# A change to a kernel

A Trainium2 kernel in raw Bass. Each change is traced through the code before it is run; then its result is given, and at the end why.

## The inputs

From the reference program:

~~~python
kernel_name = 'mk_gnn_resnorm_d4_gnn_r8_a47b42'
~~~

The reference program's inputs, by name, type and shape:

~~~text
x: float32 [6250, 96]
src: int32 [106250]
dst: int32 [106250]
edge_attr_17: float32 [106250, 17]
edge_attr_32: float32 [106250, 32]
L0_gnn_W1_msg: float32 [96, 96]
L0_gnn_W1_edge: float32 [32, 96]
L0_gnn_W1_root: float32 [96, 96]
L0_gnn_b1: float32 [96]
L0_gnn_W2_msg: float32 [96, 96]
L0_gnn_W2_edge: float32 [32, 96]
L0_gnn_W2_root: float32 [96, 96]
L0_gnn_b2: float32 [96]
L1_gnn_W1: float32 [96, 17]
L1_gnn_b1: float32 [96]
L1_gnn_W2: float32 [96, 96]
L1_gnn_b2: float32 [96]
L1_gnn_Ws: float32 [96, 96]
L1_gnn_bs: float32 [96]
L1_gnn_Wn: float32 [96, 96]
L1_gnn_bn: float32 [96]
L3_gnn_weight: float32 [96, 96]
L3_gnn_bias: float32 [96]
~~~

## The kernel

This version passes the check below. Parts that the changes do not touch are left out, as marked.

~~~python
from contextlib import ExitStack
import concourse.bass as bass
from concourse import mybir
F32 = mybir.dt.float32
BF16 = mybir.dt.bfloat16
I32 = mybir.dt.int32
I16 = mybir.dt.int16
ALU = mybir.AluOpType
ACT = mybir.ActivationFunctionType
AX = mybir.AxisListType
N, E, D = 6250, 106250, 96
DE32 = 32
COPIES = (0, 64, 96)
PART_AT = (0, 64, 96)
P = 128
QT = 4
Q = QT * P
CT = 4 * QT
CHUNK = CT * P
PAIRS = -(-E // (2 * CHUNK))
EP = PAIRS * 2 * CHUNK
# ... lines 22 to 25 left out
GROUPS = 10
GPAIRS = GROUPS // 2
NT = GT * GROUPS
NP = NT * P
GN = GT * P
GF = GT * D
# ... lines 32 to 61 left out
WIDE = 104
BAND_BLOCKS = 4
BAND = BAND_BLOCKS * P
# ... lines 65 to 90 left out
def gnn_kernel(nc, x_nodes, x_t, src_t, dst_t, dst_now, dst_before, ea17_t, ea32_t, ea17_rows, ea32_rows,
               w_l0_msg1, w_l0_root1, w_l0_edge1, w_l0_msg2, w_l0_root2, w_l0_edge2,
# ... lines 93 to 110 left out
        at = RUN * (KEY_COPY * c + 1) - 2 * ROW_EDGES * c
# ... lines 112 to 124 left out
    with ctx:
        def sb(name, shape, dt=F32, at=None):
            return (at or ctx).enter_context(nc.sbuf_tensor(name, shape, dt))
        def sem(name, at=None):
            return (at or ctx).enter_context(nc.semaphore(name))
# ... lines 130 to 157 left out
        roots = sb("roots", [P, 3, NT])
        dis, inn, outn = norms[:, 0, :], norms[:, 1, :], norms[:, 2, :]
        dis2 = sb("dis2", [P, NT])
        ident = sb("ident", [P, P])
        upper = sb("upper", [P, P])
        ones = sb("ones", [P, P])
        iota_i = sb("iota_i", [P, P], I32)
        iota_b = sb("iota_b", [P, P], BF16)
        strays = sb("strays", [P, 2])
        rel_end = sb("rel_end", [P, TILES])
        iota_key = sb("iota_key", [P, KEYS], I16)
        window_key = sb("window_key", [GATHERED, SETS], I32)
        window_key_f = sb("window_key_f", [GATHERED, SETS])
        start_at = sb("start_at", [P, NT], I32)
        start_ix = sb("start_ix", [GATHERED, SETS], I32)
        key_ix = sb("key_ix", [GATHERED, 2, SETS], I32)
        zero_row = sb("zero_row", [1, D])
        falls = sb("falls", [P, 1])
        nearest = sb("nearest", [P, 1])
        general = sb("general", [P, 1], I32)
        minus_one = sb("minus_one", [1, 1], I32)
        w_in = sb("w_in", [P, D])
        W = {}
        loads = [("msg1", w_l0_msg1), ("root1", w_l0_root1), ("edge1", w_l0_edge1),
                 ("msg2", w_l0_msg2), ("root2", w_l0_root2), ("edge2", w_l0_edge2),
# ... lines 183 to 189 stand in the diff
            hid = sb("hid", [D + 1, 2, Q], at=sparse)
# ... lines 191 to 197 stand in the diff
            hot_dst = of_back[:, 2 * QT * D:2 * QT * (D + WIDE)].rearrange("p (h t c) -> p h t c", h=2, t=QT)
            root_in = of_back[0:D + 1, 2 * QT * (D + WIDE):2 * QT * (D + WIDE) + BAND]
            band_in = of_back[0:D, 2 * QT * (D + WIDE) + BAND:2 * QT * (D + WIDE) + 2 * BAND]
            with ExitStack() as of_general:
                ea = sb("ea", [P, 2, CHUNK], at=of_general)
                keep = sb("keep", [D, 2, CHUNK], BF16, of_general)
                parts = sb("parts", [P, 2, CHUNK], BF16, of_general)
                w_parts = [sb(f"w_parts{n}", [P, D], BF16, of_general) for n in range(3)]
                msg = sb("msg", [P, 2, QT * D], at=of_general)
                edge_row = sb("edge_row", [P, ROW], at=of_general)
                edge_col = sb("edge_col", [2 * DE32, P], at=of_general)
                dst_all = sb("dst_all", [P, P], I32, of_general)
                dst_all_f = sb("dst_all_f", [P, P], at=of_general)
                dst_f = sb("dst_f", [P, 1], at=of_general)
                lower = sb("lower", [P, P], at=of_general)
                one_lo = sb("one_lo", [P, P], at=of_general)
                one_lo_t = sb("one_lo_t", [P, P], at=of_general)
                one_hi = sb("one_hi", [P, NT], at=of_general)
                place = sb("place", [P, NT], at=of_general)
                rank = sb("rank", [P, 1], at=of_general)
                found = sb("found", [P, 1], at=of_general)
                to = sb("to", [P, 1], I32, of_general)
            with ExitStack() as of_fast:
                keep_of = sb("keep_of", [D, 2, 2 * CHUNK], BF16, of_fast)
                ea_of = sb("ea_of", [P, CHUNK], at=of_fast)
# ... lines 223 to 234 left out
        banks = ctx.enter_context(nc.psum_tensor("banks", [P, 8, 512], F32))
# ... lines 236 to 240 left out
        pre_ps = banks[:, 7, 0:2 * NT]
        falls_ps = banks[:, 7, 0:1]
        one_lo_ps, edge_col_ps = banks[:, 2, 0:P], banks[0:2 * DE32, 2, 0:P]
        place_ps, count_ps = banks[:, 3, 0:NT], banks[:, 4, 0:NT]
        node_turn_ps = banks[0:D, 2:4, :].rearrange("p b c -> p (b c)")[:, 0:GN]
        y_ps = [banks[:, b, 0:GF] for b in (4, 5)]
        r_ps = [banks[:, b, 0:GF] for b in (6, 7)]
        back1_ps = banks[:, 0, 0:QT * D]
        lines_ps = banks[:, 1, 0:2 * P]
        band_ps = [banks[0:D, b, :] for b in (2, 3)]
        rows_ps = {b: banks[:, b, 0:BAND_BLOCKS * D] for b in (0, 1)}
        columns_ps = {b: banks[0:D, b, :] for b in (0, 1)}
        hists_ps = [banks[:, 6, at:at + NT] for at in (0, KEY_HI)]
        key_t_ps = [banks[:, b, 0:2 * KEY_TILES * GATHERED] for b in (6, 1)]
        window_ps = banks[:, 6, 0:KEYS]
        span_ps = banks[:, 7, 0:P]
        before_ps = banks[:, 0, 0:2 * NT]
        hid1_ps = banks[0:D, 0, :]
        wide_w_ps = [banks[:, b, 0:QT * D] for b in (4, 5)]
        sum_ps = banks[:, 0:6, 0:3 * D].rearrange("p (u j) c -> p u j c", u=2)
        dense_turn_ps = banks[0:D, 6, 0:3 * P]
        dense_y_ps = banks[:, 7, 0:3 * D]
        s_near = sem("s_near")
        s_reach = sem("s_reach")
        of_general = ExitStack()
# ... lines 266 to 271 stand in the diff
        o_prefix = sem("o_prefix", of_general)
        o_tile = sem("o_tile", of_general)
        o_load = sem("o_load", of_general)
        o_one = sem("o_one", of_general)
        o_turn = sem("o_turn", of_general)
        o_turned = sem("o_turned", of_general)
        o_found = sem("o_found", of_general)
        o_to = sem("o_to", of_general)
        o_put = sem("o_put", of_general)
        o_row = sem("o_row", of_general)
        o_col_ps = sem("o_col_ps", of_general)
        o_col = sem("o_col", of_general)
        o_ids = sem("o_ids", of_general)
        o_out = sem("o_out", of_general)
        s_msg1 = sem("s_msg1")
        s_first_weights = sem("s_first_weights")
        s_weights = sem("s_weights")
        s_ids = sem("s_ids")
        s_seq = sem("s_seq")
        s_const = sem("s_const")
        s_split = sem("s_split")
        s_keep_made = sem("s_keep_made")
        s_keep_out = sem("s_keep_out")
        s_x = sem("s_x")
        s_ones_row = sem("s_ones_row")
# ... lines 297 to 330 left out
        s_mm = in_parts("s_mm", 0, 1, 2, 3, 6)
# ... lines 332 to 380 left out
        def x_columns(g, groups=1, k=D):
            to, at = (scan, g) if g < 6 else (back, g - 6)
            return to[0:k, :, :].rearrange("p b e -> p (b e)")[:, at * GN:(at + groups) * GN]
# ... lines 384 to 395 left out
        def over_groups(eng, *stages):
            def step(i, b, known):
                for stage, lag in stages:
                    g = 2 * i + b - lag if known else None
                    if not known or 0 <= g < GROUPS:
# ... lines 401 to 406 left out
            for s in range(GROUPS, GROUPS + max(lag for _, lag in stages)):
# ... lines 408 to 429 left out
        def spread(table, i, b):
            return table[:, bass.ds((2 * i + b) * GT, GT)].unsqueeze(2).to_broadcast([P, GT, D])
        def over_units(eng, peeled, *stages):
            def step(i, b, known):
                for stage, lag in stages:
                    t = 2 * i + b - lag if known else None
                    if not known or 0 <= t < UNITS:
                        stage(i + (b - lag) // 2, (b - lag) % 2, 1 if t == UNITS - 1 else 3)
            for s in range(peeled):
                step(s // 2, s % 2, True)
            with eng.Fori(peeled // 2, TRIOS // 2) as i:
                step(i, 0, False)
                step(i, 1, False)
            for s in range(TRIOS, UNITS + max(lag for _, lag in stages)):
                step(s // 2, s % 2, True)
        def tiles_of(table, i, b, n):
            return table[:, bass.ds(3 * (2 * i + b), n), :]
        def spread_over(table, i, b, n):
            return table[:, bass.ds(3 * (2 * i + b), n)].unsqueeze(2).to_broadcast([P, n, D])
        def first_keys():
            return key_lines[:, :, :, :, :].rearrange("p c h e k -> p (c h e k)")[:, 0:KEYS].bitcast(I32)
        def near(j):
            return gath[:, :, :, :].rearrange("p b t f -> p (b t f)")[:, j * 1024:j * 1024 + NEAR].bitcast(I32)
        def reaches():
            return agg[:, :, :, :].rearrange("p b t f -> p (b t f)")[:, 0:PER * HI].bitcast(I32)
# ... lines 455 to 461 stand in the diff
            sp.dma_start(W["edge1"][:, :], w_l0_edge1).then_inc(s_first_weights, 16)
            def store_y(n, table):
                def group(i, b, first):
                    sp.wait_ge(s_y[n], 2 * i + b + 1)
                    sp.dma_start(of_group(table, i, b), y[:, b, :, :]).then_inc(s_table[n][b], 16)
                return group
            for g in range(GROUPS):
                sp.wait_ge(s_y[0], g + 1)
                sp.dma_start(of_group(tables_v[0], 0, g), of_group(x_sb, 0, g)).then_inc(s_table[0][g % 2], 16)
            sp.wait_ge(s_order, 1)
            def nodes(p):
                n = p + 1
                if p == 0:
                    over_groups(sp, (store_y(n, tables_v[1]), 0))
                elif p == 1:
                    def store_node(i, b, first):
                        sp.wait_ge(s_node[n], 2 * i + b + 1)
                        sp.dma_start(of_group(tables_v[2], i, b), node[:, b, :, :]).then_inc(s_table[n][b], 16)
                    over_groups(sp, (store_node, 0))
                elif p < 5:
                    def store_r(i, b, first):
                        sp.wait_ge(s_y[n], 2 * i + b + 1)
                        sp.dma_start(of_group(tables_v[p + 1], i, b), of_group(r_sb, i, b)).then_inc(s_table[n][b], 16)
                    over_groups(sp, (store_r, 0))
                else:
                    over_groups(sp, (store_y(n, out_v), 0))
            is_general = sp.value_load(general[0:1, 0:1], min_val=0, max_val=1)
            with sp.If(is_general > 0):
# ... lines 490 to 516 left out
                for p in range(PASSES):
                    keep_d = keep_max_d if IS_MAX[p] else keep_sum_d
                    def loads_of_pair(i, first, last):
                        for b in (0, 1):
                            q = 8 * i + 4 * b
                            at = bass.ds(CHUNK * (2 * i + b), CHUNK)
# ... lines 523 to 544 left out
                            sp.dma_start(keep[:, b, :], keep_d[0:1, at].to_broadcast([D, CHUNK])).then_inc(s_keep[b], 16)
# ... lines 546 to 549 left out
            with sp.Else():
# ... lines 551 to 558 left out
                sp.wait_ge(s_y[0], GROUPS)
                for p in range(SPARSE):
                    def load_pair(i):
                        h, at = i % 2, 2 * CHUNK * i
# ... lines 563 to 567 left out
                        sp.dma_start(ea_of[2 * DE32 * h:2 * DE32 * (h + 1), :],
                                     ea_t[:, at:at + 2 * CHUNK].rearrange("f (b e) -> b f e", b=2)).then_inc(s_ea[h], 16)
# ... lines 570 to 575 left out
                        sp.dma_start(keep_of[:, h, :], keep_max_d[0:1, at:at + 2 * CHUNK].to_broadcast([D, 2 * CHUNK]))\
                          .then_inc(s_keep[h], 16)
                    def load_root(g):
# ... lines 579 to 584 left out
                        sp.dma_start(root_in[0:D, 0:n], (x_t if p == 0 else first_t)[:, BAND * g:BAND * g + n]).then_inc(s_root_in, 16)
# ... lines 586 to 603 left out
                            for g in bands_at(p, s, 3 if p == 0 else 7):
                                store_band(g)
                def load_adjacency(n, t, j):
                    place, a = HI * n + 3 * t + j, (n + j) % ABUFS
                    if n > 0 or type(t) is not int or t > 0:
                        sp.wait_ge(d_mm, place - 2)
                        sp.sem_inc(s_passed, 1)
                    sp.dma_start(adj_in[:, a, :, :].rearrange("p c h -> p (c h)"),
                                 adjacency[bass.ds(3 * t + j, 1), :, :, :, :].rearrange("o p a c h -> (o p) (a c h)"))\
                      .then_inc(d_adj[a], 16)
                for half in (0, 1):
                    sp.wait_ge(s_adj[half], 16 * 2 * BUILT)
                sp.wait_ge(s_sel, QUARTERS * SPARSE)
                for n in range(SPARSE):
                    for j in range(3):
                        load_adjacency(n, 0, j)
                    with sp.Fori(1, TRIOS) as t:
                        for j in range(3):
                            load_adjacency(n, t, j)
                    load_adjacency(n, TRIOS, 0)
                sp.wait_ge(d_out[0], 16 * (TRIOS // 2 + 1))
                sp.wait_ge(d_out[1], 16 * (TRIOS // 2))
        @block.gpsimd
        def _(pool):
            pool.memset(ident[:, :], 1.0)
            pool.memset(upper[:, :], 1.0)
            pool.memset(ones[:, :], 1.0)
            pool.memset(zero_row[:, :], 0.0)
            pool.iota(reaches(), [[P, HI], [8, PER]], base=-(WIDE // 2), channel_multiplier=0).then_inc(s_reach, 1)
            pool.iota(iota_i[:, :], [[1, P]], base=0, channel_multiplier=0).then_inc(s_const, 1)
            pool.iota(first_keys(), [[KEY_HI, WINDOW], [1, HI]], base=0, channel_multiplier=0)
            pool.iota(window_key[:, :], [[GATHERED, SETS]], base=0, channel_multiplier=1)
            pool.drain()
            pool.tensor_copy(iota_key[:, :], first_keys())
            pool.tensor_copy(iota_b[:, :], iota_i[:, :]).then_inc(s_const, 1)
            pool.affine_select(out=ident[:, :], in_=ident[:, :], compare_op=ALU.is_equal, fill=0.0, base=0,
                               pattern=[[-1, P]], channel_multiplier=1).then_inc(s_const, 1)
            pool.affine_select(out=upper[:, :], in_=upper[:, :], compare_op=ALU.is_ge, fill=0.0, base=0,
                               pattern=[[1, P]], channel_multiplier=-1).then_inc(s_const, 1)
            pool.wait_ge(s_order, 1)
            def nodes(p):
                n = p + 1
                for b in (0, 1):
                    pool.wait_ge(s_rows[b], 16 * (STORES[b] * (p + 1) + b))
                def gather_ends(i, b, first):
                    if not first:
                        pool.wait_ge({2: s_nturn, 5: s_node}.get(p, s_agg_used)[n], 2 * i + b - 1)
                    pool.wait_ge(s_end_ix[n], 2 * i + b + 1)
                    pool.sem_inc(s_passed, 1)
                    for t in range(GT):
                        pool.indirect_dma_start(
                            agg[:, b, t, :], None, rows[:, :],
                            bass.IndirectOffsetOnAxis(ap=end_ix[:, b, t:t + 1], axis=0),
                        ).then_inc(s_agg[n][b], 16)
                over_groups(pool, (gather_ends, 0))
            is_general = pool.value_load(general[0:1, 0:1], min_val=0, max_val=1)
# ... lines 660 to 702 left out
                                    pool.indirect_dma_start(
                                        gath[:, b, t, :], None, tables[p][:, :],
                                        bass.IndirectOffsetOnAxis(ap=ids[:, 1, n:n + 1], axis=0),
                                    ).then_inc(s_gath[4 * b + k], 16)
                    def read_keys():
                        pool.wait_ge(s_key_rows, 16 * (2 * KEY_READS + 1))
                        pool.wait_ge(s_key_ix, 1)
                        for g in range(SETS):
                            pool.indirect_dma_start(
                                key_got[:, g, :, :, :].rearrange("p r e k -> p (r e k)"), None, key_runs[:, :],
                                bass.IndirectOffsetOnAxis(ap=key_ix[:, 0, g:g + 1], axis=0),
                            ).then_inc(s_key_got, 16)
                    all_pairs(gather_pair, read_keys if p == 1 else None)
        @block.tensor
        def _(pe):
            pe.wait_ge(s_const, 5)
            pe.wait_ge(s_msg1, 16)
            def products(done, to, columns, w):
                for t in range(GT):
                    m = pe.matmul(to[:, t * D:(t + 1) * D], columns[:, t * P:(t + 1) * P], W[w][0:columns.shape[0], :],
                                  start=True, stop=True)
                m.then_inc(done, 1)
            for g in range(GROUPS):
                if g % 2 == 0:
# ... lines 727 to 736 stand in the diff
            def settle():
                pe.wait_ge(s_first_weights, 32)
                pe.wait_ge(s_ones_row, 1)
                for g in range(GROUPS):
                    if g >= 2:
                        pe.wait_ge(s_copied[0], g - 1)
                    products(s_mm[0], r_ps[g % 2], x_columns(g, k=D + 1), "root1")
            def nodes(p, prefix_ps):
                n = p + 1
                if p == 0:
                    pe.wait_ge(s_weights, 16 * (len(loads) - 3))
                    pe.wait_ge(s_deg, 1)
                    pe.matmul(prefix_ps[:, 0:NT], upper[:, :], deg[:, :], start=True, stop=True)
                    pe.matmul(prefix_ps[:, NT:2 * NT], ones[:, :], deg[:, :], start=True, stop=True).then_inc(s_prefix, 1)
                    pe.wait_ge(s_ends, 1)
                def turn_nodes(i, b, first):
                    if p == 2:
                        pe.wait_ge(s_agg[n][b], 16 * GT * (i + 1))
                    else:
                        pe.wait_ge(s_node[n], 2 * i + b + 1)
                    if not (first and b == 0):
                        pe.wait_ge(s_nt[n], 2 * i + b)
                    for t in range(GT):
                        m = pe.transpose(node_turn_ps[:, t * P:(t + 1) * P],
                                         agg[:, b, t, :] if p == 2 else node[:, b, t, :], ident[:, :])
                    m.then_inc(s_nturn[n], 1)
                def multiply_y(i, b, first):
# ... lines 764 to 767 left out
                    products(s_mm[n], y_ps[b], columns_of(w, b), w)
                def multiply_r(i, b, first):
# ... lines 770 to 774 left out
                    products(s_mm[n], r_ps[b], columns_of(w, b), w)
# ... lines 776 to 782 left out
            with pe.If(is_general > 0):
                pe.wait_ge(s_y[0], GROUPS)
# ... lines 785 to 791 left out
                pe.matmul(pre_ps[:, NT:2 * NT], ones[:, :], place[:, :], start=True, stop=True).then_inc(o_prefix, 1)
# ... lines 793 to 803 left out
                for p in range(PASSES):
                    base = QUARTERS * p
                    if p < 3:
                        pe.wait_ge(s_copied[p], GROUPS)
# ... lines 808 to 817 left out
                    def edge_rows(i, k):
# ... lines 819 to 825 left out
                        for t in range(QT):
                            if KIND[p] == EDGE17:
                                lhs, w = hid[:, k % 2, t * P:(t + 1) * P], W["edge_out"]
                            else:
                                lhs, w = ea[0:DE32, b, at + t * P:at + (t + 1) * P], W["edge1" if p == 0 else "edge2"]
# ... lines 831 to 846 left out
                    def turn_back(i, k, first):
# ... lines 848 to 854 left out
                        for t in range(QT):
                            m = pe.transpose(back_ps[g8 % 2][:, t * D:(t + 1) * D],
                                             scan[0:D, b, Q * g + t:Q * (g + 1):QT], ident[0:D, 0:D])
# ... lines 858 to 890 left out
            with pe.Else():
                pe.wait_ge(s_y[0], GROUPS)
                pe.wait_ge(s_first_weights, 32)
                pe.wait_ge(s_ones_row, 1)
# ... lines 895 to 908 left out
                def turn_back(p, q):
# ... lines 910 to 917 left out
                    for t in range(QT):
                        m = pe.transpose(back1_ps[:, t * D:(t + 1) * D], scan[0:D, k // 4, at + t * P:at + (t + 1) * P],
                                         ident[0:D, 0:D])
                    m.then_inc(s_back, 1)
                def begin_band(p, g):
# ... lines 923 to 925 left out
                    if p < 2:
                        pe.wait_ge(s_root_in, 16 * (BANDS * p + g + 1))
                        pe.matmul(band_ps[g % 2][:, 0:n], W["root1" if p == 0 else "root2"][:, :], root_in[:, 0:n],
# ... lines 929 to 986 left out
                def band_products(done, g, table, w):
                    for t in range(blocks_in(g)):
                        m = pe.matmul(rows_ps[band_bank(g)][:, t * D:(t + 1) * D], table[0:W[w].shape[0], g % 2, t * P:(t + 1) * P],
                                      W[w][:, :], start=True, stop=True)
                    m.then_inc(done, 1)
                def first_products(g):
# ... lines 993 to 999 left out
                    band_products(s_mm[1], g, node_t, "msg2")
# ... lines 1001 to 1019 left out
                def second_products(g):
                    pe.wait_ge(s_nt[2], g + 1)
                    band_products(s_mm[2], g, node_t, "self")
                def third_products(g):
# ... lines 1024 to 1030 left out
                    band_products(s_mm[3], g, node_t, "neigh")
                for p in range(2):
                    if p == 0:
                        pe.wait_ge(s_weights, 16 * (len(loads) - 3))
                    else:
# ... lines 1036 to 1038 left out
                        pe.matmul(before_ps[:, NT:2 * NT], ones[:, :], deg[:, :], start=True, stop=True).then_inc(s_prefix, 1)
# ... lines 1040 to 1074 left out
                def edge_rows(q):
# ... lines 1076 to 1078 left out
                    for t in range(QT):
                        m = pe.matmul(wide_w_ps[q % 2][:, t * D:(t + 1) * D], hid[:, q % 2, t * P:(t + 1) * P],
                                      W["edge_out"][:, :], start=True, stop=True)
# ... lines 1082 to 1106 left out
                for n in range(SPARSE):
# ... lines 1108 to 1115 left out
                    def multiply(i, b, w):
# ... lines 1117 to 1120 left out
                        for j in range(w):
                            m = pe.matmul(dense_y_ps[:, j * D:(j + 1) * D], node_t[:, b, j * P:(j + 1) * P], W["l3"][:, :],
# ... lines 1123 to 1149 left out
        def _(act):
# ... lines 1151 to 1156 left out
            for g in range(GROUPS):
                act.wait_ge(s_mm[0], g + 1)
                act.activation(of_group(x_sb, 0, g), y_ps[g % 2].rearrange("p (t f) -> p t f", f=D), ACT.Copy)\
                   .then_inc(s_y[0], 1)
            act.wait_ge(s_order, 1)
            def settle():
# ... lines 1163 to 1165 left out
                for g in range(GROUPS):
                    act.wait_ge(s_mm[0], GROUPS + g + 1)
                    act.activation(of_group(r_sb, 0, g), r_ps[g % 2].rearrange("p (t f) -> p t f", f=D), ACT.Copy)\
                       .then_inc(s_copied[0], 1)
                for name, ap in loads:
                    if name not in ("msg1", "root1", "edge1"):
                        act.dma_start(W[name][:, :], ap).then_inc(s_weights, 16)
# ... lines 1173 to 1177 left out
            def nodes(p):
                n = p + 1
                each = 2 if p == 0 else 1
                def take_turned(i, b, first):
                    act.wait_ge(s_nturn[n], 2 * i + b + 1)
                    if not first:
                        act.wait_ge(s_mm[n], each * (2 * i + b - 1))
                    act.activation(node_t[0:D, b, :], node_turn_ps, ACT.Copy).then_inc(s_nt[n], 1)
                def leave_y(i, b, first):
                    act.wait_ge(s_mm[n], each * (2 * i + b) + 1)
                    if not first:
                        act.wait_ge(s_table[n][b], 16 * i)
                    act.activation(y[:, b, :, :], y_ps[b].rearrange("p (t f) -> p t f", f=D), ACT.Copy)\
                       .then_inc(s_y[n], 1)
                def leave_r(i, b, first):
                    act.wait_ge(s_mm[n], each * (2 * i + b + 1))
# ... lines 1194 to 1229 left out
            with act.If(is_general > 0):
# ... lines 1231 to 1239 left out
                for p in range(PASSES):
                    base = QUARTERS * p
                    def hidden_relu(i, k):
# ... lines 1243 to 1245 left out
                        act.activation(hid[0:D, k % 2, :], hid_ps[k % 2], ACT.Relu, bias=W["edge_in_b"][:, 0:1])\
                           .then_inc(s_hid, 1)
                    def evacuate(i, k, first):
# ... lines 1249 to 1256 left out
                        act.activation(back[:, b, g * QT * D:(g + 1) * QT * D], back_ps[g8 % 2], ACT.Copy).then_inc(s_evac, 1)
                        last_chunk = type(turn_i) is int and 2 * turn_i + b == 2 * PAIRS - 1
                        if g == 3 or last_chunk:
                            n = 1 if last_chunk else 4
                            act.wait_ge(s_evac, base + 8 * i + k - LAG + 1)
                            act.dma_start(rows_v[:, bass.ds(8 * turn_i + g8 - n + 1, n), :],
                                          back[:, b, (g - n + 1) * QT * D:(g + 1) * QT * D]
# ... lines 1264 to 1298 left out
            with act.Else():
                act.wait_ge(s_keep_made, 2)
                act.dma_start(keep_max_d[0, :].rearrange("(p n) -> p n", p=P), keep_m[:, :]).then_inc(s_keep_out, 16)
                for name, ap in loads:
                    if name not in ("msg1", "root1", "edge1"):
                        act.dma_start(W[name][:, :], ap).then_inc(s_weights, 16)
# ... lines 1305 to 1343 left out
                def take_band(p, g):
# ... lines 1345 to 1348 left out
                    if p == 2:
                        act.wait_ge(s_mm[3] if g >= 2 else s_mm[2], g - 1 if g >= 2 else BANDS)
# ... lines 1351 to 1358 left out
                def leave_y(g):
                    act.wait_ge(s_mm[1], g + 1)
                    act.wait_ge(s_table[1][g % 2], 16 * ((g + 1) // 2))
                    act.activation(y[:, g % 2, 0:blocks_in(g), :], rows_of(g), ACT.Copy).then_inc(s_y[1], 1)
                def leave_r(g):
                    act.wait_ge(s_mm[2], g + 1)
# ... lines 1365 to 1427 left out
                def hidden_relu(q):
# ... lines 1429 to 1431 left out
                    act.activation(hid[0:D, q % 2, :], hid1_ps, ACT.Relu, bias=W["edge_in_b"][:, 0:1]).then_inc(s_hid, 1)
# ... lines 1433 to 1458 left out
                                       scale=rstd[:, b, j:j + 1], bias=shift[:, b, j:j + 1])
                    act.drain()
                    for j in range(w):
                        last = act.activation(tile_of(r_sb, i, b, j), tile_of(x_sb, i, b, j), ACT.Copy,
                                              scale=outn[:, bass.ds(3 * (2 * i + b) + j, 1)])
                    last.then_inc(d_norm[1], 1)
                def normalise_y(i, b, w):
                    act.wait_ge(d_rstd[2], 2 * i + b + 1)
                    if not (type(i) is int and 2 * i + b < 2):
                        act.wait_ge(d_out[b], 16 * i)
                    for j in range(w):
                        last = act.activation(y[:, b, j, :], v[:, b, j, :], ACT.Identity,
                                              scale=rstd[:, b, j:j + 1], bias=shift[:, b, j:j + 1])
                    last.then_inc(d_norm[2], 1)
                    act.wait_ge(d_norm[2], 2 * i + b + 1)
                    act.dma_start(tiles_of(out_v, i, b, w), y[:, b, 0:w, :]).then_inc(d_out[b], 16)
                def leave_turned(i, b, w):
                    t = 2 * i + b
                    act.wait_ge(d_turn, t + 1)
                    if not (type(i) is int and t < 2):
                        act.wait_ge(d_y, t - 1)
                    act.activation(node_t[0:D, b, 0:w * P], dense_turn_ps[:, 0:w * P], ACT.Copy).then_inc(d_nt, 1)
                over_units(act, 4, (deviation(1), 0), (normalise_x, 0))
                over_units(act, 4, (deviation(2), 1), (normalise_y, 1), (leave_turned, 0))
        @block.vector
# ... lines 1484 to 1492 stand in the diff
            ve.tensor_reduce(falls[:, :], keep_s[:, :], AX.X, ALU.max)
            ve.wait_ge(s_ids, 32)
            ve.wait_ge(s_reach, 1)
            reached = y[:, :, :, :].rearrange("p b t f -> p (b t f)")[:, 0:TILES]
            ve.scalar_tensor_tensor(reached, ids[:, 0, :], float(N - 1), reaches()[:, 0:TILES], ALU.min, ALU.subtract)
            ve.drain()
            ve.tensor_reduce(strays[:, 0:1], reached, AX.X, ALU.max)
            ve.tensor_reduce(strays[:, 1:2], reached, AX.X, ALU.min)
            ve.wait_ge(s_near, 32)
            ve.tensor_tensor(near(0), near(0), near(1), ALU.bitwise_xor)
            ve.drain()
            ve.tensor_reduce(nearest[:, :], near(0), AX.X, ALU.min)
            ve.drain()
            ve.scalar_tensor_tensor(falls[:, :], nearest[:, :], float(WINDOW), falls[:, :], ALU.is_lt, ALU.max)
            ve.drain()
# ... lines 1508 to 1515 stand in the diff
                tile_ids, place_ids = (x[:, :, :, :].rearrange("p b t f -> p (b t f)")[:, 0:TILES].bitcast(I32)
                                       for x in (v, node))
                ve.tensor_scalar(tile_ids, ids[:, n, :], 7, None, ALU.arith_shift_right)
                ve.tensor_scalar(place_ids, ids[:, n, :], P - 1, None, ALU.bitwise_and)
                ve.drain()
                ve.tensor_copy(hi[k][:, :], tile_ids)
                ve.tensor_copy(lo[k][:, :], place_ids)
                ve.drain()
            def quarter_hots(side, h, q, s=0, places=iota_b):
                at = bass.ds(q * QT, QT)
                ve.tensor_tensor(hot_lo[:, h, s, :, :], lo[side][:, at].unsqueeze(2).to_broadcast([P, QT, P]),
                                 places[:, 0:P].unsqueeze(1).to_broadcast([P, QT, P]), ALU.is_equal)
                return ve.tensor_tensor(hot_hi[:, h, s, :, :], hi[side][:, at].unsqueeze(2).to_broadcast([P, QT, NT]),
                                        places[:, 0:NT].unsqueeze(1).to_broadcast([P, QT, NT]), ALU.is_equal)
            def edges_below(prefix_ps):
                ve.tensor_copy(tile_sum[:, :], prefix_ps[:, NT:2 * NT])
                ve.drain()
                ve.tensor_tensor_scan(below[:, :], ones[:, 0:NT], tile_sum[:, :], 0.0, ALU.mult, ALU.add)
                ve.drain()
                ve.tensor_tensor(below[:, :], below[:, :], tile_sum[:, :], ALU.subtract)
                ve.drain()
                ve.tensor_tensor(below[:, :], below[:, :], prefix_ps[:, 0:NT], ALU.add)
                ve.drain()
# ... lines 1539 to 1544 stand in the diff
                ve.tensor_scalar(flag[:, :], flag[:, :], 2.0, -1.0, ALU.mult, ALU.add)
                ve.drain()
                ve.tensor_scalar(keep_m[:, :], flag[:, :], BIG, None, ALU.mult).then_inc(s_keep_made, 1)
                ve.wait_ge(s_ids, 32)
                ve.drain()
                split_ids(0, "dst")
                split_ids(1, "src")
                ve.wait_ge(s_const, 5)
                ve.drain()
            def first_end_ix(p):
                    for b in (0, 1):
                        ve.tensor_copy(end_ix[:, b, :], ends[:, b * GT:(b + 1) * GT]).then_inc(s_end_ix[p + 1], 1)
            def into_parts(tiles, n, to):
                values = r_sb[:, tiles, :]
                first, second, third = (r_parts[:, to, tiles, k, :] for k in range(3))
                left = sq[:, 0:n, :]
                ve.tensor_copy(first, values)
                ve.drain()
                ve.tensor_tensor(left, values, first, ALU.subtract)
                ve.drain()
                ve.tensor_copy(second, left)
                ve.drain()
                return ve.tensor_tensor(third, left, second, ALU.subtract)
            def nodes(p):
                n = p + 1
                if p == 1:
                    ve.wait_ge(s_x, 16)
                if p < 3:
                    ve.wait_ge(s_copied[p], GROUPS)
# ... lines 1574 to 1602 left out
                def dense_sum(i, b, first):
                    products_in = y_ps[b].rearrange("p (t f) -> p t f", f=D)
# ... lines 1605 to 1607 left out
                    ve.wait_ge(s_mm[n], 2 * i + b + 1)
# ... lines 1609 to 1652 left out
            with ve.If(is_general > 0):
# ... lines 1654 to 1666 left out
                with ve.Fori(0, TILES) as t:
                    ve.wait_ge(o_load, 48 * t + 48)
                    for n, at in ((0, DST_AT), (1, SRC_AT)):
                        ve.tensor_copy(edge_row[:, at:at + 1].bitcast(I32), ids[:, n, bass.ds(t, 1)])
                    ve.tensor_scalar(one_lo[:, :], iota_b[:, 0:P], lo["dst"][:, bass.ds(t, 1)], None, ALU.is_equal)
                    ve.tensor_scalar(one_hi[:, :], iota_b[:, 0:NT], hi["dst"][:, bass.ds(t, 1)], None, ALU.is_equal)\
                      .then_inc(o_one, 1)
                    ve.tensor_copy(dst_all_f[:, :], dst_all[:, :])
                    ve.tensor_copy(dst_f[:, :], ids[:, 0, bass.ds(t, 1)])
                    ve.drain()
                    ve.scalar_tensor_tensor(dst_all_f[:, :], dst_all_f[:, :], dst_f[:, 0:1], lower[:, :],
                                            ALU.is_equal, ALU.mult)
                    ve.drain()
                    ve.tensor_reduce(rank[:, :], dst_all_f[:, :], AX.X, ALU.add)
                    ve.wait_ge(o_found, t + 1)
                    ve.tensor_tensor(below[:, :], place_ps, one_hi[:, :], ALU.mult)
                    ve.tensor_tensor(place[:, :], place[:, :], count_ps, ALU.add)
                    ve.drain()
                    ve.tensor_reduce(found[:, :], below[:, :], AX.X, ALU.add)
                    ve.drain()
                    ve.tensor_tensor(to[:, :], found[:, :], rank[:, :], ALU.add).then_inc(o_to, 1)
                ve.sem_inc(o_ids, 1)
                with ve.Fori(0, TILES) as t:
                    ve.wait_ge(o_row, 16 * t + 16)
                    ve.tensor_copy(ids[:, 0, bass.ds(t, 1)], edge_row[:, DST_AT:DST_AT + 1].bitcast(I32))
# ... lines 1692 to 1697 stand in the diff
                    def message(i, k):
                        ve.wait_ge(s_w, base + 8 * i + k + 1)
                        ve.wait_ge(s_gath[k], 16 * QT * (PAIRS * p + i + 1))
                        if not under(i, k, 2):
                            ve.wait_ge(s_turn, base + 8 * i + k - 1)
                        ve.tensor_tensor(msg[:, k % 2, :], w_ps[k % 2],
                                         gath[:, k // 4, QT * (k % 4):QT * (k % 4) + QT, :].rearrange("p t f -> p (t f)"),
                                         ALU.add if KIND[p] == EDGE32 else ALU.mult).then_inc(s_msg, 1)
                    def leave_rest(i, b, n):
                        rows_in = slice(PART_AT[n + 1], P)
                        ve.wait_ge(s_part[n], 2 * i + b + 1)
                        ve.tensor_tensor(ea[rows_in, b, :], ea[rows_in, b, :], parts[rows_in, b, :], ALU.subtract)\
                          .then_inc(s_rest[n], 1)
                    def scan_quarter(i, k, first):
                        b, at = k // 4, k % 4 * Q
                        if at == 0:
                            ve.wait_ge(s_keep[b], 16 * (PAIRS * p + i + 1))
                            if not first:
                                ve.wait_ge(s_back, base + 8 * i + k - 4)
                        if first and k == 0:
                            start = 0.0
                        else:
                            ve.wait_ge(s_scan, base + 8 * i + k)
                            start = scan[0:D, b, at - 1:at] if at else scan[0:D, 1 - b, CHUNK - 1:CHUNK]
                        ve.wait_ge(s_turn, base + 8 * i + k + 1)
                        ve.tensor_tensor_scan(scan[0:D, b, at:at + Q], keep[:, b, at:at + Q], turn_ps[k % 2],
# ... lines 1724 to 1763 left out
                    if p == 0:
                        ve.wait_ge(s_hist, QUARTERS)
                        ve.tensor_copy(deg[:, :], hist_ps).then_inc(s_deg, 1)
                        ve.drain()
                        ve.tensor_scalar(norms[:, 0, :], deg[:, :], 1.0, None, ALU.add)
                        ve.tensor_scalar(norms[:, 1, :], deg[:, :], 1.0, None, ALU.max).then_inc(s_deg, 1)
                        ve.tensor_scalar(has[:, :], deg[:, :], 0.5, None, ALU.is_gt)
                        ve.wait_ge(s_prefix, 1)
                        edges_below(pre_ps)
                        ve.scalar_tensor_tensor(below[:, :], below[:, :], -1.0 - EP, has[:, :], ALU.add, ALU.mult)
                        ve.drain()
                        ve.tensor_scalar(ends[:, 0:NT], below[:, :], float(EP), None, ALU.add).then_inc(s_ends, 1)
                        ve.drain()
                        first_end_ix(p)
                        ve.wait_ge(s_roots, 1)
                        ve.reciprocal(norms[:, 0:2, :], roots[:, 0:2, :])
                        ve.drain()
                        ve.tensor_tensor(dis2[:, :], dis, dis, ALU.mult)
                    elif p == 3:
                        ve.wait_ge(s_hist, 2 * QUARTERS)
                        ve.tensor_scalar(outn[:, :], hist_ps, 1.0, None, ALU.max).then_inc(s_deg, 1)
                        ve.wait_ge(s_roots, 2)
                        ve.reciprocal(outn[:, :], roots[:, 0, :])
                        ve.drain()
# ... lines 1788 to 1793 stand in the diff
                ve.wait_ge(s_y[0], GROUPS)
                ve.tensor_copy(span_ps, iota_b[:, :])
                ve.wait_ge(s_next, 32)
                ve.drain()
                ve.tensor_tensor(part[:, :].bitcast(F32), ids[:, 0, :], part[:, :], ALU.is_equal)
                ve.drain()
                ve.scalar_tensor_tensor(rel_end[:, :], part[:, :].bitcast(F32), float(64 * P), rel_end[:, :], ALU.mult, ALU.add)
                ve.drain()
                def scan_quarter(p, q):
                    i, k, base = quarter_of(p, q)
                    b, at = k // 4, k % 4 * Q
                    if k == 0:
                        ve.wait_ge(s_keep[i % 2], 16 * pair_loaded(p, i))
                    if at == 0 and (p > 0 or q > 0):
                        ve.wait_ge(s_back, base + q - 4)
                    if q == 0:
                        start = 0.0
                    else:
                        ve.wait_ge(s_scan, base + q)
                        start = scan[0:D, b, at - 1:at] if at else scan[0:D, 1 - b, CHUNK - 1:CHUNK]
                    ve.wait_ge(s_turn, base + q + 1)
                    ve.tensor_tensor_scan(scan[0:D, b, at:at + Q], keep_of[:, i % 2, CHUNK * b + at:CHUNK * b + at + Q], turn_ps[q % 2],
                                          start, ALU.min, ALU.max).then_inc(s_scan, 1)
                def hots_in_span(q, of):
                    return ve.tensor_tensor(hot_dst[:, q % 2, :, :],
# ... lines 1819 to 1895 left out
                def rectify(p, g):
                    n, b = P * blocks_in(g), g % 2
                    ve.wait_ge(s_band_out, BANDS * p + g + 1)
                    if p == 0 and g >= 2:
                        ve.wait_ge(s_mm[1], g - 1)
                        ve.wait_ge(s_first_t[b], 16 * (g // 2))
                    elif p == 1 and g >= 2:
                        ve.wait_ge(s_mm[2], g - 1)
                    elif p == 1:
                        ve.wait_ge(s_mm[1], BANDS)
# ... lines 1906 to 1918 left out
                def add_sums(g):
                    b, w = g % 2, blocks_in(g)
                    ve.wait_ge(s_mm[3], g + 1)
# ... lines 1922 to 2038 left out
def kernel(x, src, dst, edge_attr_17, edge_attr_32, L0_gnn_W1_msg, L0_gnn_W1_edge, L0_gnn_W1_root, L0_gnn_b1,
# ... lines 2040 to 2044 left out
    def padded(a, size, fill=0):
        a = np.asarray(a)
        return np.concatenate([a, np.full((size - a.shape[0],) + a.shape[1:], fill, a.dtype)])
# ... lines 2048 to 2050 left out
    before = np.concatenate([np.full((1,), -1, dst.dtype), dst[:-1]])
    inputs = {
# ... lines 2053 to 2056 left out
        "w_l0_msg1": L0_gnn_W1_msg, "w_l0_root1": np.vstack([L0_gnn_W1_root, L0_gnn_b1]), "w_l0_edge1": L0_gnn_W1_edge,
# ... lines 2058 to 2066 left out
    for name, a in inputs.items():
        a = np.ascontiguousarray(a)
        arrays[f"in_{name}"] = a
        args[name] = nc.dram_tensor(f"in_{name}", a.shape, mybir.dt.from_np(a.dtype), kind="ExternalInput").ap()
# ... lines 2071 to 2074 left out
~~~

## The check

Each version is built for the chip and then run in the instruction-level simulator with its race detector on. The run must end, and the outputs must be finite and agree with the reference within bounds. A version can fail by a data race, a semaphore race, a deadlock, NaN or inf, wrong values, a read of memory that it has not written, or a refusal by the build. The simulator fills memory that was never written with NaN and refuses most reads of bytes that still belong to an earlier tile.

## Change 1, to the kernel above

~~~diff
--- before.py
+++ after.py
@@ -183,7 +183,7 @@
                  ("edge_in_b", b_edge_in), ("edge_out", w_edge_out),
                  ("self", w_self), ("neigh", w_neigh), ("l3", w_l3)]
         for name, ap in loads:
-            W[name] = sb(f"w_{name}", list(ap.shape))
+            W[name] = sb(f"w_{name}", [P, D] if name == "msg1" else list(ap.shape))
         with ExitStack() as sparse:
             src_ix = sb("src_ix", [P, 2, CT], I32, sparse)
             gath = sb("gath", [P, 2, CT, D], at=sparse)
@@ -191,7 +191,7 @@
             back = sb("back", [P, 2, CT * D], at=sparse)
             hot_lo = sb("hot_lo", [P, 2, 2, QT, P], BF16, sparse)
             hot_hi = sb("hot_hi", [P, 2, 2, QT, NT], BF16, sparse)
-            scan = sb("scan", [D + 1, 2, CHUNK], at=sparse)
+            scan = sb("scan", [P, 2, CHUNK], at=sparse)
             of_back = back[:, :, :].rearrange("p b x -> p (b x)")
             back_of = of_back[:, 0:2 * QT * D].rearrange("p (h x) -> p h x", h=2)
             msg_now = back_of
@@ -266,6 +266,7 @@
         s_falls = sem("s_falls")
         s_falls_sum = sem("s_falls_sum")
         s_order = sem("s_order")
+        s_zero_rows = [sem(f"s_zero_rows{n}") for n in (0, 1)]
         o_hot = sem("o_hot", of_general)
         o_hist = sem("o_hist", of_general)
         o_hist_all = sem("o_hist_all", of_general)
@@ -455,7 +456,7 @@
         block = ctx.enter_context(nc.Block())
         @block.sync
         def _(sp):
-            sp.dma_start(W["msg1"][:, :], w_l0_msg1).then_inc(s_msg1, 16)
+            sp.dma_start(W["msg1"][0:D, :], w_l0_msg1).then_inc(s_msg1, 16)
             for n in range(GPAIRS):
                 sp.dma_start(x_columns(2 * n, 2), x_t[:, 2 * n * GN:2 * (n + 1) * GN]).then_inc(s_x_t[n], 16)
             sp.dma_start(W["root1"][:, :], w_l0_root1).then_inc(s_first_weights, 16)
@@ -727,10 +728,11 @@
                     pe.wait_ge(s_x_t[g // 2], 16)
                 if g >= 2:
                     pe.wait_ge(s_y[0], g - 1)
-                products(s_mm[0], y_ps[g % 2], x_columns(g), "msg1")
-                if g == 4:
-                    pe.wait_ge(s_falls, 1)
-                    pe.matmul(falls_ps, ones[:, :], falls[:, :], start=True, stop=True).then_inc(s_falls_sum, 1)
+                if g in (0, 6):
+                    pe.wait_ge(s_zero_rows[g // 6], 1)
+                products(s_mm[0], y_ps[g % 2], x_columns(g, k=P), "msg1")
+            pe.wait_ge(s_falls, 1)
+            pe.matmul(falls_ps, ones[:, :], falls[:, :], start=True, stop=True).then_inc(s_falls_sum, 1)
             pe.wait_ge(s_order, 1)
             def columns_of(w, b):
                 return node_t[0:W[w].shape[0], b, :]
@@ -1484,9 +1486,12 @@
         def _(ve):
             ve.memset(eps[:, :], EPS)
             ve.memset(ends[:, NT:], 0)
+            ve.memset(W["msg1"][D:P, :], 0.0)
+            ve.memset(x_columns(0, 6, k=P)[D:P, :], 0.0).then_inc(s_zero_rows[0], 1)
             ve.memset(w_in[DE32:COPIES[1], :], 0.0)
             ve.memset(hid[D:D + 1, :, :], 1.0)
             ve.memset(node_t[D:D + 1, :, :], 1.0).then_inc(s_const, 1)
+            ve.memset(x_columns(6, 4, k=P)[D:P, :], 0.0).then_inc(s_zero_rows[1], 1)
             ve.wait_ge(s_seq, 32)
             ve.tensor_tensor(keep_s[:, :], part[:, :], flag[:, :].bitcast(I32), ALU.is_lt)
             ve.drain()
@@ -1508,8 +1513,6 @@
             ve.scalar_tensor_tensor(falls[:, :], strays[:, 0:1], WIDE - 0.5, falls[:, :], ALU.is_gt, ALU.max)
             ve.drain()
             ve.scalar_tensor_tensor(falls[:, :], strays[:, 1:2], -0.5, falls[:, :], ALU.is_lt, ALU.max).then_inc(s_falls, 1)
-            ve.memset(scan[D:D + 1, :, :], 1.0)
-            ve.memset(back[D:D + 1, :, :], 1.0).then_inc(s_ones_row, 1)
             ve.wait_ge(s_falls_sum, 1)
             ve.tensor_scalar(general[:, :], falls_ps, 0.5, None, ALU.is_gt).then_inc(s_order, 1)
             def split_ids(n, k):
@@ -1539,6 +1542,7 @@
             ve.wait_ge(s_const, 5)
             ve.wait_ge(s_order, 1)
             def settle():
+                ve.wait_ge(s_mm[0], GROUPS)
                 ve.tensor_tensor(flag[:, :], part[:, :], flag[:, :].bitcast(I32), ALU.is_equal)
                 ve.drain()
                 ve.tensor_copy(keep_s[:, :], flag[:, :]).then_inc(s_keep_made, 1)
@@ -1692,6 +1696,8 @@
                     ve.tensor_copy(ids[:, 1, bass.ds(t, 1)], edge_row[:, SRC_AT:SRC_AT + 1].bitcast(I32)).then_inc(o_ids, 1)
                 ve.wait_ge(s_seq, 64)
                 settle()
+                ve.memset(scan[D:D + 1, :, :], 1.0)
+                ve.memset(back[D:D + 1, :, :], 1.0).then_inc(s_ones_row, 1)
                 for p in range(PASSES):
                     base = QUARTERS * p
                     keep_op, take_op = (ALU.min, ALU.max) if IS_MAX[p] else (ALU.mult, ALU.add)
@@ -1788,6 +1794,7 @@
                     nodes(p)
             with ve.Else():
                 settle()
+                ve.memset(root_in[D:D + 1, :], 1.0).then_inc(s_ones_row, 1)
                 ve.memset(part[:, :], -1).then_inc(s_next_free, 1)
                 ve.memset(key_lines[TILES % P:P, KEY_BLOCKS - 1, :, :, :], -1.0)
                 ve.tensor_tensor(rel_end[:, :], ids[:, 0, :], reaches()[:, 0:TILES], ALU.subtract)
~~~

### Trace

**Step 1. The hunks in order.**
- `W["msg1"]` grows from 96 to 128 partitions. `scan` grows from 97 to 128 partitions. Their free sizes stay the same.
- Two semaphores, `s_zero_rows0` and `s_zero_rows1`, are added on `ctx`.
- The msg1 DMA now targets rows 0:96.
- PE: the msg1 products take `k=P`, with waits on `s_zero_rows` at g = 0 and 6. The falls matmul (bank 7) moves from g == 4 to after the loop.
- VE start: three memsets of rows 96:128 (`W["msg1"]`, the `scan` columns, the `back` columns), two of them with increments.
- VE: the two ones-row memsets and their `s_ones_row` increment leave the common code.
- VE `settle`: gains a wait `s_mm[0] >= GROUPS`.
- VE general branch: the ones rows are written after `settle()`.
- VE Else branch: `root_in[D:D+1, :]` is set to 1 after `settle()`, with `s_ones_row`.

**Step 2. Space and shape.** An SBUF tensor with fewer partitions still reserves its bytes on all 128. `scan` stays 2 * 2048 * 4 = 16384 bytes per partition and `w_msg1` stays 384. `back` was already [P, ...]. SBUF use is unchanged. Are 2 more semaphores available? The declarations are largely left out, so the total cannot be formed. This stays an open, small risk.

**Step 3. Are all bytes of the widened matmul written?** NT must cover 6250 / 128, so 49 tiles; with 10 groups, GT = 5 fits, making GN = 640 (the line for GT is left out). `x_columns(g, k=P)` for g = 0 is `scan[0:128]` columns 0:640; for g = 5 it is 3200:3840, within 4096. For g = 6 it is `back[0:128]` columns 0:640; for g = 9 it is 1920:2560, within 3072. `x_columns(0, 6, k=P)[D:P]` zeroes scan columns 0:3840, and `x_columns(6, 4, k=P)[D:P]` zeroes back columns 0:2560. Rows 0:96 come from the x_t DMAs with the default k = D. For n = 2, groups 4 and 5 lie in scan; for n = 3, groups 6 and 7 lie in back, so no DMA crosses the split. `W["msg1"]` rows 0:96 come from the DMA and rows 96:128 from the memset. Every operand byte has a writer, and the extra 32 contraction rows add 0 * 0.

**Step 4. Are those writes ordered before the reads?** At g = 0 PE waits for `s_zero_rows[0] >= 1`. That increment sits on the scan memset, which follows the W memset on VE. VectorE's queue is strict FIFO and the next operation starts after the previous one's pipeline empties, so one increment on the later memset covers both. At g = 6, `g // 6` is 1, and `s_zero_rows[1]` sits on the back memset. Group 7 onward follows in PE order. The DMAs touch partitions 0:96 and the memsets 96:128, so they share no bytes. The start partition 96 with 32 rows is a whole quadrant. Each semaphore has one incrementer. Ordering holds.

**Step 5. Does a moved wait close a cycle?** VE issues all its zero memsets before `ve.wait_ge(s_seq, 32)`, its first printed wait, so they depend on nothing printed. PE at g >= 2 needs `s_y[0] >= g - 1`, which ACT raises from `s_mm[0]`: at g = 2 one evacuation, at g = 9 eight. ACT finishes ten groups before waiting for `s_order`. PE then waits for `s_falls`, which VE raises from DMA and Pool results. VE next waits for `s_falls_sum`, which follows the ten products, and raises `s_order`. SP waits for `s_y[0]` in its ten stores before `s_order`. The chain is acyclic.

**Step 6. Falls matmul and PSUM.** It writes `banks[:, 7, 0:1]` while ACT may still read `y_ps` in banks 4 and 5. Those are different banks. VE reads `falls_ps` after `s_falls_sum`, and PE goes past `s_order` only after that read. There is no collision.

**Step 7. Does the ones row overwrite a zero row still being read?** `root_in` covers back columns from 2 * 4 * (96 + 104) = 1600 to 2112, inside groups 8 and 9 of x_columns. Row 96 there must not be overwritten until the last msg1 product ends. `settle` begins with `ve.wait_ge(s_mm[0], GROUPS)`, and each product group increments once on its last matmul; matmuls complete in program order. At 10 all reads are over. Root1 products can only push the count beyond 10 after `s_ones_row`, so they cannot meet this wait early. The zero-then-one writes by VE are separated by many drains.

**Step 8. Else branch: who needs the ones?** PE waits `s_y[0]`, `s_first_weights`, then `s_ones_row >= 1`, and `begin_band` reads `root_in[:, 0:n]` with root1 or root2. The memset covers all 512 columns of row 96. `load_root` writes only `root_in[0:D, ...]`. `back_of` ends at 768, `hot_dst` spans 768:1600 and `band_in` starts at 2112, so none of these touches the row. Does VE need PE before the memset? `settle` waits on `s_mm[0]`, `s_ids` and `s_const`, all satisfied before the branch. ACT's wait for `s_keep_made` of 2 is met inside `settle`. No cycle. The scan ones row is now absent here; the printed Else code reads `scan[0:D, ...]` only, and `x_columns(g, k=D + 1)` is printed only in PE's `settle`.

**Step 9. General branch.** The ones come after VE's sorting loops, which wait on PE's `o_found`. If PE called its own `settle()` before that loop, its `s_ones_row` wait would block those finds. The position of the call lies in left-out lines. The rows are written whole for the root1 products, and PE's wait orders them. This branch runs only if the order test fails. The test checks falls in the dst order, strays and near repeats; which way the drawn inputs go is not printed.

**Step 10. Other users of the changed shape.** `columns_of` and `band_products` slice by `W[w].shape[0]`; the printed names are msg2, self, neigh, and a variable `w` in `nodes`. The msg1 weights serve only the first product in the printed code. ACT's loads skip msg1, root1 and edge1, so load counts are unchanged. The Else ones write precedes `ve.memset(part...)`, which is unrelated.

**Step 11. Weighing.** No printed line yields a fault. The riskiest access is the `root_in` ones row over columns that groups 8 and 9 read as zeros, closed by `ve.wait_ge(s_mm[0], GROUPS)`. What remains is unseen: the place of PE's `settle()` call in the general branch, the semaphore total, and any hidden user of the removed ones rows. The forecast is a pass, with a deadlock as the likeliest alternative.

Verdict before the run: it passes the check (chance of passing: 86 in 100).

### Result

The version passed the check. It also gave the right result on a Trainium2 chip.

## Why change 1 passed

A near version failed with a data race:

~~~text
RaceCondition: Serialization hazard (Pool instruction with Q7 core 6 writing SBUF partitions 96-111 then Pool instruction with Q7 core 0 writing SBUF partitions 96-111): the earlier instruction is Pool instruction #7 and engine Pool is only synchronized with Pool instructions through #4 when the current instruction issues; two Q7 cores both reading, or both writing, the same 16 SBUF partitions at the same time can corrupt data and hang the Pool engine (seen on trn2 hardware). Make the Pool engine wait for the earlier instruction's completion before it issues the current one.
Earlier instruction:
[cut]
~~~

From that version to this one:

~~~diff
--- before.py
+++ after.py
@@ -631,5 +631,4 @@
             pool.memset(ones[:, :], 1.0)
             pool.memset(zero_row[:, :], 0.0)
-            pool.memset(back[D:P, :, :], 0.0).then_inc(s_zero_rows[1], 1)
             pool.iota(reaches(), [[P, HI], [8, PER]], base=-(WIDE // 2), channel_multiplier=0).then_inc(s_reach, 1)
             pool.iota(iota_i[:, :], [[1, P]], base=0, channel_multiplier=0).then_inc(s_const, 1)
@@ -1489,8 +1488,9 @@
             ve.memset(ends[:, NT:], 0)
             ve.memset(W["msg1"][D:P, :], 0.0)
-            ve.memset(scan[D:P, :, :], 0.0).then_inc(s_zero_rows[0], 1)
+            ve.memset(x_columns(0, 6, k=P)[D:P, :], 0.0).then_inc(s_zero_rows[0], 1)
             ve.memset(w_in[DE32:COPIES[1], :], 0.0)
             ve.memset(hid[D:D + 1, :, :], 1.0)
             ve.memset(node_t[D:D + 1, :, :], 1.0).then_inc(s_const, 1)
+            ve.memset(x_columns(6, 4, k=P)[D:P, :], 0.0).then_inc(s_zero_rows[1], 1)
             ve.wait_ge(s_seq, 32)
             ve.tensor_tensor(keep_s[:, :], part[:, :], flag[:, :].bitcast(I32), ALU.is_lt)
~~~

The easiest place to break is who zeroes rows 96:128 of `back`, which the 128-row msg1 products read from group 6 on. In this version VectorE does it: `ve.memset(x_columns(6, 4, k=P)[D:P, :], 0.0).then_inc(s_zero_rows[1], 1)`, and PE waits on `s_zero_rows[g // 6]` at g = 6.

The near version did it on Pool with `back[D:P, :, :]`. Q7 cores are counted from the operand's start partition, so that memset gives partitions 96-111 to core 0. A Pool instruction starting at partition 0 gives them to core 6. The message names this pair of cores, with Pool synchronised only through #4 while the earlier instruction is #7. It is cut before naming the instructions. Likely the earlier one is a full-height memset such as `pool.memset(ones[:, :], 1.0)` and the later one the `back` memset. The buffers differ; shared partitions suffice.

The rule comes from the message: two cores must not write the same 16 partitions unordered. The GPSIMD page adds that consecutive Pool instructions are no barrier. With the line on VectorE, the Pool prologue's printed operands all start at partition 0.

The later ones row in `root_in`, back columns 1600:2112, cannot race with the reads of groups 8 and 9, because `settle` first waits `s_mm[0]` at GROUPS, 10.

The trace in hindsight. The forecast was right. Steps 3, 4 and 7 decide it: every operand byte has a writer, the waits order it, and the ones row waits for ten product groups.

Step 4 is false in "the next operation starts after the previous one's pipeline empties". The VectorE page says an instruction that is not held starts earlier, and the `scan` memset starts in the same quadrant, 96, as the `W["msg1"]` memset before it, so it is not held. The in-order queue remains as the reason.

The trace never weighed which engine should do the zeroing. The pass settles the semaphore total of step 2. Step 9 rested on left-out lines; which branch the inputs took is not printed, so the other is not shown to have run.

To carry over. When a Pool instruction starting at partition 96 joins Pool instructions starting at partition 0, check for a completion wait between them even if their buffers differ, because the Q7 cores are counted from each operand's start partition.
